# A change to a kernel

A Trainium2 kernel in raw Bass. Each change is traced through the code before it is run; then its result is given, and at the end why.

## The inputs

From the reference program:

~~~python
kernel_name = 'mk_xattn_ffn_d4_seqx_r8_e4fb69'
~~~

The reference program's inputs, by name, type and shape:

~~~text
x: float32 [64, 64, 128]
ctx_768: float32 [64, 64, 96]
L0_xattn_Wq: float32 [128, 1024]
L0_xattn_Wk: float32 [96, 1024]
L0_xattn_Wv: float32 [96, 1024]
L0_xattn_Wo: float32 [1024, 128]
L0_xattn_bo: float32 [128]
L0_ffn_w1: float32 [8, 128, 352]
L0_ffn_w3: float32 [8, 128, 352]
L0_ffn_w2: float32 [8, 352, 128]
L1_xattn_W_d2v: float32 [128, 96]
L1_xattn_b_d2v: float32 [128]
L1_xattn_W_img: float32 [128, 128]
L1_xattn_b_img: float32 [128]
L1_xattn_W_txt: float32 [128, 128]
L1_xattn_b_txt: float32 [128]
L1_xattn_W_att0: float32 [64, 128]
L1_xattn_b_att0: float32 [64]
L1_xattn_W_att1: float32 [64, 128]
L1_xattn_b_att1: float32 [64]
L1_xattn_W_f1: float32 [512, 256]
L1_xattn_b_f1: float32 [512]
L1_xattn_W_f2: float32 [128, 512]
L1_xattn_b_f2: float32 [128]
L1_ffn_W1: float32 [512, 128]
L1_ffn_b1: float32 [512]
L1_ffn_W2: float32 [128, 512]
L1_ffn_b2: float32 [128]
L2_xattn_wq: float32 [128, 128]
L2_xattn_bq: float32 [128]
L2_xattn_wk: float32 [96, 128]
L2_xattn_bk: float32 [128]
L2_xattn_wv: float32 [96, 128]
L2_xattn_bv: float32 [128]
L2_xattn_wo: float32 [128, 128]
L2_xattn_bo: float32 [128]
L2_ffn_w_ln1: float32 [128]
L2_ffn_w_ln2: float32 [128]
L2_ffn_W_kvd: float32 [128, 32]
L2_ffn_W_qd: float32 [128, 32]
L2_ffn_W_ku: float32 [32, 64]
L2_ffn_W_qu: float32 [32, 64]
L2_ffn_W_vu: float32 [32, 128]
L2_ffn_W_ropeq: float32 [32, 64]
L2_ffn_W_ropek: float32 [128, 64]
L2_ffn_W_o: float32 [128, 128]
L2_ffn_Wg_s: float32 [128, 128]
L2_ffn_Wu_s: float32 [128, 128]
L2_ffn_Wd_s: float32 [128, 128]
L2_ffn_Wg_r: float32 [7, 128, 128]
L2_ffn_Wu_r: float32 [7, 128, 128]
L2_ffn_Wd_r: float32 [7, 128, 128]
L2_ffn_W_router: float32 [128, 7]
L2_ffn_routing_bias: float32 [7]
L3_xattn_Wq: float32 [128, 1024]
L3_xattn_Wk: float32 [96, 1024]
L3_xattn_Wv: float32 [96, 1024]
L3_xattn_Wo: float32 [1024, 128]
L3_xattn_bo: float32 [128]
L3_ffn_W1: float32 [8, 128, 512]
L3_ffn_b1: float32 [8, 512]
L3_ffn_W2: float32 [8, 512, 128]
L3_ffn_b2: float32 [8, 128]
L3_ffn_Wr: float32 [128, 8]
L3_ffn_br: float32 [8]
~~~

## The kernel

This version passes the check below. Parts that the changes do not touch are left out, as marked.

~~~python
from contextlib import ExitStack
import concourse.bass as bass
from concourse import mybir
F32 = mybir.dt.float32
BF16 = mybir.dt.bfloat16
ALU = mybir.AluOpType
ACT = mybir.ActivationFunctionType
AX = mybir.AxisListType
RMAX = bass.bass_isa.ReduceOp.max
RADD = bass.bass_isa.ReduceOp.add
P = 128
D = 128
C = 96
BATCH, SEQ = 64, 64
# ... lines 15 to 25 left out
    def new(cls, nc, name):
        sem = nc.alloc_semaphore(name)
        cls.live.append(sem)
        return sem
# ... lines 30 to 35 left out
def after(eng, sem, count):
    if not isinstance(count, int) or count > 0:
        eng.wait_ge(sem, count)
# ... lines 39 to 51 left out
        def sb(name, shape, dt=F32):
            return ctx.enter_context(nc.sbuf_tensor(name, shape, dt))
        self.x = sb("x", [P, TILES, D])
        self.ctxT = sb("ctxT", [C + 1, TOK])
# ... lines 56 to 60 left out
        self.tmp = sb("tmp", [P, TILES])
# ... lines 62 to 65 left out
        self.ones = sb("ones", [P, P])
# ... lines 67 to 69 left out
        self.ps = [ctx.enter_context(nc.psum_tensor(f"bank{2 * i}_{2 * i + 1}", [P, 2, 512], F32))
                   for i in range(3)]
        self.r6 = ctx.enter_context(nc.psum_tensor("bank6", [P, 512], F32))
# ... lines 73 to 77 left out
        sem = self.load_even if side == "even" else self.load_odd
# ... lines 79 to 83 left out
    def __init__(self, nc, ctx, tag):
        self.chain = Signals.new(nc, f"{tag}_stat_step")
        self.root = Signals.new(nc, f"{tag}_root_ready")
        self.ready = Signals.new(nc, f"{tag}_rstd_ready")
def norm_stats_vector(dve, k, n, rms=False):
    me, mo = k.stats[:, :, 1], k.stats[:, :, 4]
    step = 0
    def link(ins):
        nonlocal step
        step += 1
        ins.then_inc(n.chain, 1)
        dve.wait_ge(n.chain, step)
# ... lines 96 to 117 left out
def norm_root_scalar(act, k, n, rms=False):
    act.wait_ge(n.chain, RMS_STEPS if rms else NORM_STEPS)
    act.activation(k.tmp2[:, :], k.var[:, :], ACT.Sqrt,
                   bias=0.0 if rms else k.eps[:, 0:1]).then_inc(n.root, 1)
# ... lines 122 to 127 left out
        self.k, self.kc, self.vc, self.scale = k, kc, vc, scale
        def sb(name, shape, dt=F32):
            return ctx.enter_context(nc.sbuf_tensor(f"{tag}_{name}", shape, dt))
        def sem(name):
            return Signals.new(nc, f"{tag}_{name}")
# ... lines 133 to 145 left out
        self.norm = NormSems(nc, ctx, tag)
# ... lines 147 to 153 left out
        self.shifted = sem("shifted")
# ... lines 155 to 158 left out
        self.turned = sem("turned")
# ... lines 160 to 164 left out
        self.updated = sem("updated")
        self.stats_done = sem("stats_done")
# ... lines 167 to 184 left out
        last = pe.transpose(a.T[:, p // 4, (p % 4) * P:(p % 4 + 1) * P],
                            a.prob[s % 2][:, 2 * p:2 * p + 2, :].rearrange("p h k -> p (h k)"),
                            a.k.ident[:, :])
# ... lines 188 to 203 left out
        last = pe.matmul(a.k.r6[:, 0:D], a.oT[:, h, :], a.wo[:, h, :], start=h == 0,
                         stop=h == H - 1 and bias is None)
    if bias is not None:
        last = pe.matmul(a.k.r6[:, 0:D], a.k.ones[0:1, :], bias, start=False, stop=True)
# ... lines 208 to 211 left out
        last = pe.transpose(a.k.r7[:, j * P:(j + 1) * P], a.xn[par][:, j, :], a.k.ident[:, :])
# ... lines 213 to 266 left out
        last = normalise(dve, a.k, a.xn[par][:, j:j + 1, :], m * 2 + j)
    last.then_inc(a.xn_ready, 1)
def copy_xnT_scalar(act, a, m, par, before=None):
# ... lines 270 to 275 left out
    def sb(name, shape):
        return ctx.enter_context(k.nc.sbuf_tensor(f"{tag}_{name}", shape, F32))
    class Fold:
        m = sb("m", [D, H, C])
        turned = [sb(f"turned{i}", [P, D + 2 * C]) for i in range(2)]
# ... lines 281 to 284 left out
        w_ready = Signals.new(k.nc, f"{tag}_w_ready")
# ... lines 286 to 299 left out
    wq, wk, wv, wo, _ = wide_weights(k)
# ... lines 301 to 369 left out
        bias = wide_weights(k)[4]
# ... lines 371 to 487 left out
QUAD = 4 * P
QUADS = TOK // QUAD
def linked(eng, sem):
    count = [0]
    def link(ins):
        count[0] += 1
        ins.then_inc(sem, 1)
        eng.wait_ge(sem, count[0])
    return link
# ... lines 497 to 499 left out
    def __init__(self, k, ctx, tag, rms=False, weight=None, xnT=None, xn_all=None):
        def sb(name, shape):
            return ctx.enter_context(k.nc.sbuf_tensor(f"{tag}_{name}", shape, F32))
        def sem(name):
            return Signals.new(k.nc, f"{tag}_{name}")
        self.k, self.rms, self.weight = k, rms, weight
        self.xnT = sb("xnT", [D, TOK]) if xnT is None else xnT
        self.groups = 2 if xn_all is None else QUADS
        self.xn = [sb(f"xn{i}", [P, 4, D]) for i in range(2)] if xn_all is None else [
            xn_all[:, 4 * n:4 * n + 4, :] for n in range(QUADS)]
        self.norm = NormSems(k.nc, ctx, tag)
        self.xn_ready = sem("xn_ready")
        self.turned = sem("turned")
        self.ready = sem("xnT_ready")
    def vector(self, dve):
        k = self.k
        norm_stats_vector(dve, k, self.norm, self.rms)
        for n in range(QUADS):
            if self.groups == 2:
                after(dve, self.turned, n - 1)
            for j in range(4):
                if self.rms:
                    last = dve.tensor_scalar(self.xn[n % self.groups][:, j, :], k.x[:, 4 * n + j, :],
                                             k.rstd[:, 4 * n + j:4 * n + j + 1], None, ALU.mult)
                else:
                    last = normalise(dve, k, self.xn[n % self.groups][:, j:j + 1, :], 4 * n + j)
            last.then_inc(self.xn_ready, 1)
    def tensor(self, pe, n):
        pe.wait_ge(self.xn_ready, n + 1)
        after(pe, self.ready, n - 1)
        bank = (self.k.r6, self.k.r7)[n % 2]
        for j in range(4):
            last = pe.transpose(bank[:, j * P:(j + 1) * P], self.xn[n % self.groups][:, j, :],
                                self.k.ident[:, :])
        last.then_inc(self.turned, 1)
# ... lines 535 to 551 left out
    w1, w3, w2 = ffn0_weights(k)
# ... lines 553 to 557 left out
def ffn0(k, load_next):
    nc = k.nc
    with ExitStack() as ctx:
        def sb(name, shape):
            return ctx.enter_context(nc.sbuf_tensor(f"l0f_{name}", shape, F32))
        def sem(name):
            return Signals.new(nc, f"l0f_{name}")
        tr = Turned(k, ctx, "l0f")
        w1, w3, w2 = ffn0_weights(k)
        gated = [sb(f"gated{i}", [P, QUAD]) for i in range(2)]
        hidden = [sb(f"hidden{i}", [P, QUAD]) for i in range(2)]
        gate_done, up_done = sem("gate_done"), sem("up_done")
        gated_ready, hidden_ready = sem("gated_ready"), sem("hidden_ready")
        down_done, down_ready = sem("down_done"), sem("down_ready")
        back_done, updated, stats_done = sem("back_done"), sem("updated"), sem("stats_done")
# ... lines 573 to 632 left out
        def _(dve):
# ... lines 634 to 640 left out
            for n in range(QUADS):
                dve.wait_ge(back_done, n + 1)
                xq = k.x[:, 4 * n:4 * n + 4, :].rearrange("p a d -> p (a d)")
# ... lines 644 to 648 left out
class Experts:
    def __init__(self, k, ctx, tag, xnT, experts, up, down, gated, bias1=None, bias2=None, weight=None):
        def sb(name, shape):
            return ctx.enter_context(k.nc.sbuf_tensor(f"{tag}_{name}", shape, F32))
        def sem(name):
            return Signals.new(k.nc, f"{tag}_{name}")
        self.k, self.xnT, self.experts, self.up, self.down = k, xnT, experts, up, down
        self.gated, self.bias1, self.bias2, self.weight = gated, bias1, bias2, weight
        self.chunks = 1 if gated else 4
        self.hidden = [sb(f"hidden{i}", [P, self.chunks, GT]) for i in range(2)]
        if gated:
            self.silu = [sb(f"silu{i}", [P, GT]) for i in range(2)]
            self.silu_ready = sem("silu_ready")
        self.up_done = sem("up_done")
        self.hidden_ready = sem("hidden_ready")
        self.down_done = sem("down_done")
        self.added = sem("added")
        self.stats_done = sem("stats_done")
    def loop(self, eng, unit):
        E = self.experts
        def pair(g0, static):
# ... lines 670 to 685 left out
    def tensor(self, pe):
        E = self.experts
        self.up_tensor(pe, 0, 0, 0, 0)
        def unit(v, g, e, par):
# ... lines 690 to 700 left out
            last.then_inc(self.down_done, 1)
        self.loop(pe, unit)
    def scalar(self, act):
        def unit(v, g, e, par):
# ... lines 705 to 712 left out
            for c in range(4):
                last = act.activation(self.hidden[par][:, c, :],
                                      banks[:, c // 2, (c % 2) * GT:(c % 2 + 1) * GT], ACT.Gelu,
                                      bias=self.bias1[:, 4 * e + c:4 * e + c + 1])
            last.then_inc(self.hidden_ready, 1)
        self.loop(act, unit)
    def vector(self, dve):
        k, E = self.k, self.experts
        def multiply(v, par):
# ... lines 722 to 724 left out
            dve.tensor_tensor(self.hidden[par][:, 0, :], self.silu[par][:, :], k.ps[par][:, 1, 0:GT],
                              ALU.mult).then_inc(self.hidden_ready, 1)
        if self.gated:
            multiply(0, 0)
        def unit(v, g, e, par):
            if self.gated and not (isinstance(v, int) and v == GROUPS * E - 1):
                multiply(v + 1, 1 - par)
            dve.wait_ge(self.down_done, v + 1)
# ... lines 733 to 737 left out
            else:
                for j in range(2):
                    xt = k.x[:, bass.ds(g * 2 + j, 1), :].rearrange("p a d -> p (a d)")
                    w = self.weight[:, bass.ds((g * 2 + j) * 8 + e, 1)]
                    last = dve.scalar_tensor_tensor(xt, k.ps[2][:, par, j * D:(j + 1) * D], w, xt,
                                                    ALU.mult, ALU.add)
                last.then_inc(self.added, 1)
            if e == E - 1:
# ... lines 746 to 748 left out
                        k.stats[:, bass.ds(g * 2 + j, 1), :].rearrange("p a d -> p (a d)"),
                        k.x[:, bass.ds(g * 2 + j, 1), :].rearrange("p a d -> p (a d)"))
# ... lines 751 to 784 stand in the diff
    return (w[:, 0:512].rearrange("p (c n) -> p c n", n=D), w[:, 512:1024],
            w[:, 1024:1028], w[0:1, 1028:1028 + D])
def load_ffn1(sp, k):
    w1, w2, b1, b2 = ffn1_weights(k)
    d = k.dram
    k.load(sp, "odd", w1, d["L1_ffn_W1"].rearrange("(c p) n -> p c n", p=P))
    k.load(sp, "odd", w2, d["L1_ffn_W2"])
# ... lines 792 to 794 left out
def ffn1(k, load_next):
    nc = k.nc
    with ExitStack() as ctx:
        def sb(name, shape):
            return ctx.enter_context(nc.sbuf_tensor(f"l1f_{name}", shape, F32))
        def sem(name):
            return Signals.new(nc, f"l1f_{name}")
        tr = Turned(k, ctx, "l1f")
        w1, w2, b1, b2 = ffn1_weights(k)
# ... lines 804 to 811 stand in the diff
        block = ctx.enter_context(nc.Block())
        @block.sync
        def _(sp):
# ... lines 815 to 824 stand in the diff
                last.then_inc(turned, 1)
# ... lines 826 to 828 left out
            pe.wait_ge(copied, 2)
            ex.tensor(pe)
        @block.scalar
        def _(act):
            norm_root_scalar(act, k, tr.norm)
            act.wait_ge(turned, 2)
            act.copy(up[:, 0, :], k.ps[0][:, 0, :]).then_inc(copied, 1)
            act.copy(down[:, 0, :, :].rearrange("p c n -> p (c n)"), k.ps[0][:, 1, :]).then_inc(copied, 1)
            for n in range(QUADS):
                tr.scalar(act, n)
# ... lines 839 to 849 stand in the diff
    def __init__(self, k, ctx, tag, experts):
        def sb(name, shape):
            return ctx.enter_context(k.nc.sbuf_tensor(f"{tag}_{name}", shape, F32))
        def sem(name):
            return Signals.new(k.nc, f"{tag}_{name}")
        self.k, self.E = k, experts
        self.index = sb("index", [P, TILES, experts])
        self.score = sb("score", [P, TILES, experts])
        self.soft = sb("soft", [P, TILES, experts])
        self.cand = sb("cand", [P, TILES, experts])
        self.hot = [sb(f"hot{i}", [P, TILES, experts]) for i in range(2)]
        self.top = [sb(f"top{i}", [P, TILES]) for i in range(2)]
        self.first = sb("first", [P, TILES])
        self.weight = sb("weight", [P, TILES * 8])
        self.index_ready = sem("index_ready")
        self.scored = sem("scored")
        self.ready = sem("score_ready")
        self.soft_ready = sem("soft_ready")
        self.step = sem("route_step")
        self.done = sem("routed")
    def tensor(self, pe, xnT, w, bias):
        for t in range(TILES):
            out = self.k.ps[2][:, 0, t * self.E:(t + 1) * self.E]
            pe.matmul(out, xnT[:, t * P:(t + 1) * P], w, start=True, stop=False)
            last = pe.matmul(out, self.k.ones[0:1, :], bias, start=False, stop=True)
        last.then_inc(self.scored, 1)
# ... lines 876 to 897 left out
def load_ffn3(sp, k):
    w1, w2, wr, br = ffn3_weights(k)
# ... lines 900 to 913 left out
class Places:
    def __init__(self, k, ctx, ro):
        def sb(name, shape, dt=F32):
            return ctx.enter_context(k.nc.sbuf_tensor(f"place_{name}", shape, dt))
        def sem(name):
            return Signals.new(k.nc, f"place_{name}")
        self.k, self.ro = k, ro
        self.before = sb("before", [P, P])
        self.not_first = sb("not_first", [P, E3, TILES])
        self.slot_index = sb("slot_index", [1, SLOTS, E3 - 1])
        self.count = sb("count", [P, E3, TILES])
# ... lines 925 to 949 left out
    def tensor(self, pe):
        pe.wait_ge(self.consts, 3)
        pe.wait_ge(self.chosen, 1)
        hot = self.ro.hot[0][:, :, :].rearrange("p t e -> p (t e)")
        n = TILES * E3
        pe.matmul(self.k.ps[2][:, 0, 0:n], self.before[:, :], hot, start=True, stop=True)
        pe.matmul(self.k.ps[2][:, 1, 0:n], self.k.ones[:, :], hot, start=True, stop=True).then_inc(
            self.counted, 1)
# ... lines 958 to 987 left out
def ffn3(k, out):
    nc = k.nc
    with ExitStack() as ctx:
        def sb(name, shape):
            return ctx.enter_context(nc.sbuf_tensor(f"l3f_{name}", shape, F32))
        def sem(name):
            return Signals.new(nc, f"l3f_{name}")
        w1, w2, wr, br = ffn3_weights(k)
# ... lines 996 to 999 left out
        rows = [sb(f"rows{i}", [P, D]) for i in range(4)]
        results = sb("results", [P, SLOTS, D])
        xsT = [sb(f"xsT{i}", [D, P]) for i in range(2)]
        hidden = [sb(f"hidden{i}", [P, F3]) for i in range(4)]
# ... lines 1004 to 1006 left out
        tr = Turned(k, ctx, "l3f", xn_all=xn)
# ... lines 1008 to 1013 left out
        up_done, biased, hidden_ready = sem("up_done"), sem("biased"), sem("hidden_ready")
        hidden_turned, hiddenT_ready = sem("hidden_turned"), sem("hiddenT_ready")
        down_done, result_ready, results_out = sem("down_done"), sem("result_ready"), sem("results_out")
        gathered = [sem(f"gathered{i}") for i in range(4)]
        updated, x_out = sem("updated"), sem("x_out")
# ... lines 1019 to 1137 left out
        def _(dve):
# ... lines 1139 to 1153 left out
            def bias(j, s):
# ... lines 1155 to 1164 left out
            def result(j, s):
                e = pl.of_slot(dve, j)
                dve.wait_ge(down_done, j + 1)
# ... lines 1168 to 1181 left out
            for n in range(4):
# ... lines 1183 to 1186 left out
                last.then_inc(updated, 1)
ROUND = 1.5 * 2.0 ** 23
F1X = 512
LINEARS = ("d2v", "img", "txt", "att0", "att1", "f1", "f2")
# ... lines 1191 to 1193 left out
    for name, rows, n in (("d2v", D, C), ("img", D, D), ("txt", D, D), ("att0", 64, D), ("att1", 64, D),
                          ("f1", D, 4 * 2 * D), ("f2", D, F1X), ("b_d2v", D, 1), ("b_img", D, 1),
                          ("b_txt", D, 1), ("b_att0", D, 1), ("b_att1", D, 1), ("b_f1", D, 4),
                          ("b_f2", 1, D)):
# ... lines 1198 to 1215 left out
class Rounding:
    INPUTS = ("ctx", "vis", "img", "x", "cat", "h")
    def __init__(self, k, tag, sb):
        self.k = k
        n = len(self.INPUTS)
        self.parts = sb("parts", [P, n, 32])
        self.peak = sb("peak", [P, n])
        self.top = sb("top", [P, n])
        self.scale = sb("scale", [P, n])
        self.inverse = sb("inverse", [P, n])
        self.out_scale = sb("out_scale", [P, 8])
# ... lines 1227 to 1232 stand in the diff
        return dve.tensor_reduce(self.parts[0:value.shape[0], i, n:n + 1], value, AX.X, ALU.max,
                                 apply_absolute_value=True)
    def scale_vector(self, dve, link, name, count, linears, w_scale):
        i = self.INPUTS.index(name)
        dve.tensor_reduce(self.peak[:, i:i + 1], self.parts[:, i, 0:count], AX.X, ALU.max).then_inc(
# ... lines 1238 to 1240 left out
        link(dve.tensor_scalar(self.scale[:, i:i + 1], self.top[:, i:i + 1], 1e-8, 1.0 / 127.0, ALU.max,
                               ALU.mult))
        link(dve.reciprocal(self.inverse[:, i:i + 1], self.scale[:, i:i + 1]))
        for name in linears:
# ... lines 1245 to 1260 stand in the diff
    loaded = k.loads["even"]
    with ExitStack() as outer:
        def keep(name, shape, dt=F32):
            return outer.enter_context(nc.sbuf_tensor(f"l1x_{name}", shape, dt))
        w_scale = keep("w_scale", [P, 8])
        f1T = keep("f1T", [P, 2, F1X], BF16)
        f2T = keep("f2T", [P, 4, D], BF16)
# ... lines 1268 to 1274 stand in the diff
            def sb(name, shape, dt=F32):
                return ctx.enter_context(nc.sbuf_tensor(f"l1x_{name}", shape, dt))
# ... lines 1277 to 1283 stand in the diff
                  for name in ("d2v", "img", "txt", "att0", "att1")}
            prob = [sb(f"prob{i}", [P, 4, SEQ]) for i in range(2)]
            padded = [sb(f"padded{i}", [P, 4, P]) for i in range(2)]
            probT = [sb(f"probT{i}", [P, 4, P]) for i in range(2)]
# ... lines 1288 to 1294 stand in the diff
            ready = {n: sem(f"{n}_ready") for n in names}
            round_ready = {n: sem(f"{n}_rounded") for n in ("ctx", "vis", "img", "x")}
            scored, top_ready, shifted = sem("scored"), sem("top_ready"), sem("shifted")
            exp_ready, total_ready, share_ready = sem("exp_ready"), sem("total_ready"), sem("share_ready")
            prob_ready, turned, probT_ready = sem("prob_ready"), sem("turned"), sem("probT_ready")
# ... lines 1300 to 1303 left out
            def quad(n):
                return slice(n * QUAD, (n + 1) * QUAD)
            @block.sync
            def _(sp):
# ... lines 1308 to 1316 stand in the diff
                for i, name in enumerate(("att0", "att1")):
                    for part in range(2):
# ... lines 1319 to 1328 left out
                last.then_inc(w_turned, 1)
                for n in range(QUADS):
                    tr.tensor(pe, n)
                pe.wait_ge(w_ready, 7)
                for name, src, banks in (("vis", "ctx", k.ps[0]), ("img", "vis", k.ps[1])):
                    rows, weight = (C, wT["d2v"]) if name == "vis" else (D, wT["img"])
                    for n in range(QUADS):
                        pe.wait_ge(round_ready[src], n + 1)
# ... lines 1337 to 1339 left out
                for n in range(QUADS):
                    pe.wait_ge(round_ready["img"], n + 1)
# ... lines 1342 to 1345 left out
                for n in range(QUADS):
                    pe.wait_ge(round_ready["x"], n + 1)
                    after(pe, ready["txt"], n - 1)
                    pe.matmul(k.ps[2][:, n % 2, :], wT["txt"][:, :], rounded[:, quad(n)], start=True,
                              stop=True).then_inc(done["txt"], 1)
                pe.wait_ge(ready["txt"], QUADS)
# ... lines 1352 to 1372 left out
                def turn(v):
# ... lines 1374 to 1378 left out
                    last.then_inc(turned, 1)
# ... lines 1380 to 1391 left out
                for v in range(len(units)):
# ... lines 1393 to 1395 left out
                        turn_keys(v + 1)
                        turn(v + 1)
# ... lines 1398 to 1404 stand in the diff
                act.copy(wT["txt"][:, :], k.ps[0][:, 0, 2 * D:3 * D]).then_inc(w_ready, 1)
                for j in range(2):
# ... lines 1407 to 1412 stand in the diff
                    i = LINEARS.index(linear)
                    for n in range(QUADS):
                        act.wait_ge(done[name], n + 1)
# ... lines 1416 to 1421 stand in the diff
                        act.wait_ge(done["key"], 2 * n + j + 1)
# ... lines 1423 to 1428 stand in the diff
                    act.activation(fused[:, quad(n)], k.ps[2][:, n % 2, :], ACT.Identity, bias=w["b_txt"],
                                   scale=rn.out_scale[:, i:i + 1]).then_inc(ready["txt"], 1)
                def copy_tokens(v):
                    act.wait_ge(keys_turned, v + 1)
                    after(act, weighed, v - 1)
                    act.copy(tokens[v % 2][:, :, :].rearrange("p a n -> p (a n)"), k.ps[2][:, 0, :]).then_inc(
                        tokens_ready, 1)
                def exp(v):
                    act.wait_ge(shifted, v + 1)
                    act.activation(prob[v % 2][:, :, :], prob[v % 2][:, :, :], ACT.Exp,
                                   scale=float(D) ** -0.5).then_inc(exp_ready, 1)
                def copy_probT(v):
                    act.wait_ge(turned, v + 1)
# ... lines 1442 to 1453 left out
                        copy_probT(v + 1)
            @block.vector
# ... lines 1456 to 1484 stand in the diff
                    link(dve.tensor_reduce(average[:, 8 * n:8 * n + 8],
                                           img[:, quad(n)].rearrange("p (b s) -> p b s", s=SEQ), AX.X,
                                           ALU.add))
# ... lines 1488 to 1504 stand in the diff
                    scores = k.ps[0][:, i, 0:4 * SEQ].rearrange("p (a n) -> p a n", n=SEQ)
                    dve.tensor_reduce(top[i][:, :], scores, AX.X, ALU.max).then_inc(top_ready, 1)
                    dve.wait_ge(top_ready, v + 1)
                    after(dve, prob_ready, 2 * v - 2)
                    dve.tensor_tensor(prob[i][:, :, :], scores, spread(top[i][:, :], SEQ),
                                      ALU.subtract).then_inc(shifted, 1)
                def divide(v):
                    i = v % 2
                    dve.wait_ge(exp_ready, v + 1)
                    dve.tensor_reduce(total[i][:, :], prob[i][:, :, :], AX.X, ALU.add).then_inc(total_ready, 1)
# ... lines 1515 to 1532 left out
            def _(pool):
# ... lines 1534 to 1537 left out
                for v in range(len(units)):
                    pool.wait_ge(share_ready, v + 1)
                    after(pool, turned, v - 1)
                    for b in range(2):
                        rows = slice(b * SEQ, (b + 1) * SEQ)
                        pool.tensor_tensor(padded[v % 2][rows, :, rows], prob[v % 2][rows, :, :],
                                           spread(share[v % 2][rows, :], SEQ), ALU.mult).then_inc(prob_ready, 1)
        with ExitStack() as ctx:
            def sb(name, shape, dt=F32):
                return ctx.enter_context(nc.sbuf_tensor(f"l1y_{name}", shape, dt))
# ... lines 1548 to 1559 stand in the diff
            def quad(n):
# ... lines 1561 to 1569 stand in the diff
                    avg = rounded_average[:, 8 * n:8 * n + 8].rearrange("p (b a) -> p b a", a=1).to_broadcast(
                        [P, 8, SEQ])
                    for pair in range(2):
                        after(pe, hidden_ready, 2 * n - 1 + pair)
                        for i in range(2):
                            cols = slice((2 * pair + i) * P, (2 * pair + i + 1) * P)
                            out = k.ps[pair][:, i, :]
                            pe.matmul(out, f1T[:, 0, cols], rounded[:, quad(n)], start=True, stop=False)
                            last = pe.matmul(out, f1T[:, 1, cols], avg, start=False, stop=True)
# ... lines 1579 to 1585 stand in the diff
                                             rounded_h[n % 2][:, c, j * P:(j + 1) * P], f2T[:, c, :],
                                             start=c == 0, stop=c == 3)
                    last.then_inc(down_done, 1)
# ... lines 1589 to 1595 stand in the diff
                        act.wait_ge(up_done, 2 * n + pair + 1)
                        for i in range(2):
                            c = 2 * pair + i
# ... lines 1599 to 1641 stand in the diff
                        last.then_inc(stats_done, 1)
# ... lines 1643 to 1648 stand in the diff
    def __init__(self, k, ctx, tag):
        def sb(name, shape):
            return ctx.enter_context(k.nc.sbuf_tensor(f"{tag}_{name}", shape, F32))
        self.q = k.odd[:, 4352:4352 + TOK]
        self.k = sb("k_all", [D, TOK])
        self.v = sb("v_all", [P, BATCH, VCOLS])
        self.own = sb("own", [P, H])
        self.parity = sb("parity", [P, 16])
        self.masks_in = Signals.new(k.nc, f"{tag}_masks_in")
        self.ones_ready = Signals.new(k.nc, f"{tag}_ones_ready")
# ... lines 1659 to 1661 left out
    def ones_gpsimd(self, pool):
        v = self.v[:, :, :].rearrange("p b (c n) -> p (b c) n", n=PAIR)
        for half_at in range(2):
            rows = slice(half_at * SEQ, (half_at + 1) * SEQ)
            for par in range(2):
                pool.memset(v[rows, :, 16 + par:17 + par], 1.0 if par == half_at else 0.0).then_inc(
# ... lines 1668 to 1672 left out
def narrow_attention(k, tag, nw, wo, bias, mask, load_next):
    nc = k.nc
    scale = 8.0 ** -0.5
    own_dve = 4
    with ExitStack() as ctx:
        def sb(name, shape):
            return ctx.enter_context(nc.sbuf_tensor(f"{tag}_{name}", shape, F32))
        def sem(name):
            return Signals.new(nc, f"{tag}_{name}")
# ... lines 1682 to 1693 left out
        scored, top_ready, shifted = sem("scored"), sem("top_ready"), sem("shifted")
        exp_ready, turned, probT_ready = sem("exp_ready"), sem("turned"), sem("probT_ready")
        weighed, share_ready, heads_ready = sem("weighed"), sem("share_ready"), sem("heads_ready")
        heads_turned, headsT_ready = sem("heads_turned"), sem("headsT_ready")
        projected, updated, stats_done = sem("projected"), sem("updated"), sem("stats_done")
        block = ctx.enter_context(nc.Block())
        AHEAD = 2
        def own(eng, u, s, hs, ready):
# ... lines 1702 to 1704 left out
            eng.tensor_tensor(keys[s % 2][:, hs, :], kt, spread(nw.own[:, hs], P), ALU.mult).then_inc(ready, 1)
# ... lines 1706 to 1709 left out
        def _(pe):
            def scores(u, s):
# ... lines 1712 to 1718 left out
                for j in range(2):
                    for b in range(2):
                        rows = slice(b * SEQ, (b + 1) * SEQ)
# ... lines 1722 to 1733 left out
            def weigh(t, s):
# ... lines 1735 to 1737 left out
                for p in range(H // 2):
                    for b in range(2):
                        rows = slice(b * SEQ, (b + 1) * SEQ)
# ... lines 1741 to 1756 left out
            def slot(t, s):
# ... lines 1758 to 1760 left out
                before = not (isinstance(t, int) and t == 0)
# ... lines 1762 to 1874 left out
            def sem(name):
                return Signals.new(nc, f"l2x_{name}")
# ... lines 1877 to 1940 left out
    for name, rows, n in (("kvd", D, L2), ("qd", D, L2), ("ku", L2, 64), ("qu", L2, 64), ("vu", L2, D),
                          ("ropeq", L2, 64), ("ropek", D, 64), ("o", D, D), ("router", D, 8),
                          ("ln1", D, 1), ("ln2", D, 1), ("bias", 1, 8)):
# ... lines 1944 to 1967 left out
    _, _, w = ffn2_weights(k)
# ... lines 1969 to 1973 left out
            def sb(name, shape):
                return ctx.enter_context(nc.sbuf_tensor(f"mla_{name}", shape, F32))
            def sem(name):
                return Signals.new(nc, f"mla_{name}")
# ... lines 1978 to 2104 left out
        tr = Turned(k, ctx, "l2f", rms=True, weight=w["ln2"])
# ... lines 2106 to 2157 left out
        norm = NormSems(nc, ctx, "l2n")
        y_ready = Signals.new(nc, "l2n_y_ready")
        stats_done = Signals.new(nc, "l2n_stats_done")
# ... lines 2161 to 2177 left out
        updated = Signals.new(nc, "l2e_updated")
        stats_done = Signals.new(nc, "l2e_stats_done")
# ... lines 2180 to 2220 left out
        def sem(name):
            return Signals.new(nc, name)
# ... lines 2223 to 2286 left out
        Signals.live = []
# ... lines 2288 to 2311 left out
    for name, value in {**inputs, **shape_constants()}.items():
# ... lines 2313 to 2320 left out
~~~

## The check

Each version is built for the chip and then run in the instruction-level simulator with its race detector on. The run must end, and the outputs must be finite and agree with the reference within bounds. A version can fail by a data race, a semaphore race, a deadlock, NaN or inf, wrong values, a read of memory that it has not written, or a refusal by the build. The simulator fills memory that was never written with NaN and refuses most reads of bytes that still belong to an earlier tile.

## Change 1, to the kernel above

~~~diff
--- before.py
+++ after.py
@@ -751,34 +751,45 @@
                 last.then_inc(self.stats_done, 1)
         self.loop(dve, unit)
 class Ternary:
-    def __init__(self, k, ctx, tag, floor, width):
+    def __init__(self, k, ctx, tag, floor, weights):
         def sb(name, shape):
             return ctx.enter_context(k.nc.sbuf_tensor(f"{tag}_{name}", shape, F32))
-        self.k, self.floor = k, floor
-        self.sums = sb("tern_sums", [P, 1])
-        self.scale = sb("tern_scale", [P, 1])
-        self.cut = sb("tern_cut", [P, 2])
-        self.low = sb("tern_low", [P, width])
+        self.k, self.floor, self.weights = k, floor, weights
+        self.sums = sb("tern_sums", [P, len(weights)])
+        self.cut = sb("tern_cut", [P, 2, len(weights)])
+        self.low = [sb(f"tern_low{i}", [P, w.shape[1]]) for i, w in enumerate(weights)]
         self.sums_ready = Signals.new(k.nc, f"{tag}_tern_sums")
         self.total_done = Signals.new(k.nc, f"{tag}_tern_total")
-        self.step = Signals.new(k.nc, f"{tag}_tern_step")
-        self.count = 0
-    def tensor(self, pe, rows):
-        self.count += 1
-        pe.wait_ge(self.sums_ready, self.count)
-        pe.matmul(self.k.ps[2][:, 1, 0:1], self.k.ones[0:rows, :], self.sums[0:rows, :], start=True,
+        self.made = Signals.new(k.nc, f"{tag}_tern_made")
+    def tensor(self, pe):
+        pe.wait_ge(self.sums_ready, 1)
+        pe.matmul(self.k.ps[2][:, 1, 0:len(self.weights)], self.k.ones[:, :], self.sums[:, :], start=True,
                   stop=True).then_inc(self.total_done, 1)
-def ternary_vector(dve, tn, nth, link, w, out, size, scale_out):
-    rows, n = w.shape
-    dve.tensor_reduce(tn.sums[0:rows, :], w, AX.X, ALU.add, apply_absolute_value=True).then_inc(
-        tn.sums_ready, 1)
-    dve.wait_ge(tn.total_done, nth + 1)
-    link(dve.tensor_scalar(scale_out, tn.k.ps[2][:, 1, 0:1], 1.0 / size, tn.floor, ALU.mult, ALU.max))
-    link(dve.tensor_scalar(tn.cut[:, 0:1], scale_out, 0.5, None, ALU.mult))
-    link(dve.tensor_scalar(tn.cut[:, 1:2], scale_out, -0.5, None, ALU.mult))
-    link(dve.tensor_scalar(tn.low[0:rows, 0:n], w, tn.cut[0:rows, 1:2], None, ALU.is_lt))
-    link(dve.scalar_tensor_tensor(out, w, tn.cut[0:rows, 0:1], tn.low[0:rows, 0:n], ALU.is_gt,
-                                  ALU.subtract))
+    def vector(self, dve, link, scales):
+        n = len(self.weights)
+        link(dve.memset(self.sums[:, :], 0.0))
+        for i, w in enumerate(self.weights):
+            last = dve.tensor_reduce(self.sums[0:w.shape[0], i:i + 1], w, AX.X, ALU.add,
+                                     apply_absolute_value=True)
+        last.then_inc(self.sums_ready, 1)
+        dve.wait_ge(self.total_done, 1)
+        for i, w in enumerate(self.weights):
+            last = dve.tensor_scalar(scales[:, i:i + 1], self.k.ps[2][:, 1, i:i + 1],
+                                     1.0 / (w.shape[0] * w.shape[1]),
+                                     self.floor, ALU.mult, ALU.max)
+        link(last)
+        for i, factor in enumerate((0.5, -0.5)):
+            last = dve.tensor_scalar(self.cut[:, i, :], scales[:, 0:n], factor, None, ALU.mult)
+        link(last)
+        for i, w in enumerate(self.weights):
+            rows = w.shape[0]
+            last = dve.tensor_scalar(self.low[i][0:rows, :], w, self.cut[0:rows, 1, i:i + 1], None, ALU.is_lt)
+        link(last)
+        for i, w in enumerate(self.weights):
+            rows = w.shape[0]
+            last = dve.scalar_tensor_tensor(w, w, self.cut[0:rows, 0, i:i + 1], self.low[i][0:rows, :],
+                                            ALU.is_gt, ALU.subtract)
+        last.then_inc(self.made, 1)
 F1 = 512
 def ffn1_weights(k):
     w = k.odd
@@ -804,8 +815,9 @@
         up = sb("up", [D, 1, F1])
         down = sb("down", [P, 1, 4, D])
         scales = sb("scales", [P, 2])
-        tn = Ternary(k, ctx, "l1f", 1e-8, F1)
-        turned, copied, made = sem("weights_turned"), sem("weights_ready"), sem("ternary_made")
+        weights = (w1.rearrange("p c n -> p (c n)"), w2)
+        tn = Ternary(k, ctx, "l1f", 1e-8, weights)
+        step, turned, copied = sem("step"), sem("weights_turned"), sem("weights_ready")
         ex = Experts(k, ctx, "l1f", tr.xnT, 1, up, down, False, bias1=b1,
                      bias2=b2.rearrange("p (e n) -> p e n", e=1))
         loaded = k.loads["odd"]
@@ -815,10 +827,9 @@
             load_next(sp)
         @block.tensor
         def _(pe):
-            tn.tensor(pe, P)
-            tn.tensor(pe, P)
-            for i, w in enumerate((w1.rearrange("p c n -> p (c n)"), w2)):
-                pe.wait_ge(made, i + 1)
+            tn.tensor(pe)
+            pe.wait_ge(tn.made, 1)
+            for i, w in enumerate(weights):
                 for c in range(4):
                     last = pe.transpose(k.ps[0][:, i, c * P:(c + 1) * P], w[:, c * P:(c + 1) * P],
                                         k.ident[:, :])
@@ -839,11 +850,9 @@
             ex.scalar(act)
         @block.vector
         def _(dve):
-            link = linked(dve, tn.step)
+            link = linked(dve, step)
             dve.wait_ge(k.load_odd, loaded)
-            for i, w in enumerate((w1.rearrange("p c n -> p (c n)"), w2)):
-                ternary_vector(dve, tn, i, link, w, w, F1 * D, scales[:, i:i + 1])
-                dve.sem_inc(made, 1)
+            tn.vector(dve, link, scales)
             tr.vector(dve)
             ex.vector(dve)
 class Router:
@@ -1227,6 +1236,12 @@
         self.peaks_ready = Signals.new(k.nc, f"{tag}_round_peaks")
         self.top_ready = Signals.new(k.nc, f"{tag}_round_top")
         self.step = Signals.new(k.nc, f"{tag}_scale_step")
+        self.round = sb("round", [P, 1])
+        self.tmp = [sb(f"round_tmp{i}", [P, QUAD]) for i in range(2)]
+        self.scaled = Signals.new(k.nc, f"{tag}_scaled")
+        self.shifted = {}
+        for name in self.INPUTS:
+            self.shifted[name] = Signals.new(k.nc, f"{tag}_shifted_{name}")
         self.done = 0
     def peak_vector(self, dve, name, n, value):
         i = self.INPUTS.index(name)
@@ -1245,16 +1260,20 @@
             j = LINEARS.index(name)
             link(dve.tensor_tensor(self.out_scale[:, j:j + 1], self.scale[:, i:i + 1],
                                    w_scale[:, j:j + 1], ALU.mult))
+        dve.sem_inc(self.scaled, 1)
     def gpsimd(self, pool, names):
         for n, name in enumerate(names):
             i = self.INPUTS.index(name)
             pool.wait_ge(self.peaks_ready, n + 1)
             pool.partition_all_reduce(self.top[:, i:i + 1], self.peak[:, i:i + 1], P, RMAX).then_inc(
                 self.top_ready, 1)
-    def round_vector(self, dve, link, name, out, value, tmp):
+    def shift_scalar(self, act, name, out, value):
         i, rows = self.INPUTS.index(name), value.shape[0]
-        link(dve.tensor_scalar(tmp, value, self.inverse[0:rows, i:i + 1], ROUND, ALU.mult, ALU.add))
-        return dve.tensor_scalar(out, tmp, -ROUND, 127.0, ALU.add, ALU.min)
+        act.activation(out, value, ACT.Identity, bias=self.round[0:rows, :],
+                       scale=self.inverse[0:rows, i:i + 1]).then_inc(self.shifted[name], 1)
+    def round_vector(self, dve, name, n, out, shifted):
+        dve.wait_ge(self.shifted[name], n + 1)
+        return dve.tensor_scalar(out, shifted, -ROUND, 127.0, ALU.add, ALU.min)
 def attention1(k, load_next):
     nc = k.nc
     w = attention1_weights(k)
@@ -1268,7 +1287,6 @@
         rounded = keep("rounded", [P, TOK], BF16)
         average = keep("average", [P, BATCH])
         rounded_average = keep("rounded_average", [P, BATCH], BF16)
-        tmp = keep("tmp", [P, QUAD])
         rn = Rounding(k, "l1x", keep)
         fused = keep("fused", [D, TOK])
         with ExitStack() as ctx:
@@ -1277,7 +1295,7 @@
             def sem(name):
                 return Signals.new(nc, f"l1x_{name}_")
             tr = Turned(k, ctx, "l1x", xnT=fused)
-            tn = Ternary(k, ctx, "l1x", 1e-5, 4 * 2 * D)
+            tn = Ternary(k, ctx, "l1x", 1e-5, [w[name] for name in LINEARS])
             keys = [sb(f"keysT{j}", [D, TOK]) for j in range(2)]
             vis, img = keys
             wT = {name: sb(f"{name}T", [C if name == "d2v" else D, D], BF16)
@@ -1288,7 +1306,7 @@
             tokens = [sb(f"tokens{i}", [P, 4, P]) for i in range(2)]
             top, total, share = ([sb(f"{n}{i}", [P, 4]) for i in range(2)] for n in ("top", "total", "share"))
             zeroed = sem("zeroed")
-            made, w_turned, w_ready = sem("made"), sem("w_turned"), sem("w_ready")
+            w_turned, w_ready = sem("w_turned"), sem("w_ready")
             step = sem("step")
             names = ("vis", "img", "key", "txt")
             done = {n: sem(f"{n}_done") for n in names}
@@ -1308,9 +1326,8 @@
                 load_next(sp)
             @block.tensor
             def _(pe):
-                for _ in LINEARS:
-                    tn.tensor(pe, P)
-                pe.wait_ge(made, len(LINEARS))
+                tn.tensor(pe)
+                pe.wait_ge(tn.made, 1)
                 for i, name in enumerate(("d2v", "img", "txt")):
                     n = C if name == "d2v" else D
                     pe.transpose(k.ps[0][0:n, 0, i * D:(i + 1) * D], w[name], k.ident[:, :])
@@ -1398,7 +1415,6 @@
                     weigh(v)
             @block.scalar
             def _(act):
-                norm_root_scalar(act, k, tr.norm)
                 act.wait_ge(w_turned, 1)
                 act.copy(wT["d2v"][:, :], k.ps[0][0:C, 0, 0:D]).then_inc(w_ready, 1)
                 act.copy(wT["img"][:, :], k.ps[0][:, 0, D:2 * D]).then_inc(w_ready, 1)
@@ -1407,6 +1423,17 @@
                     act.copy(wT[f"att{j}"][:, :], k.ps[0][:, 1, j * D:(j + 1) * D]).then_inc(w_ready, 1)
                 act.copy(f1T[:, :, :], k.ps[1][:, :, :]).then_inc(w_ready, 1)
                 act.copy(f2T[:, :, :].rearrange("p c n -> p (c n)"), k.ps[2][:, 0, :]).then_inc(w_ready, 1)
+                def shift(nth, name, value, before):
+                    act.wait_ge(rn.scaled, nth)
+                    rows = value.shape[0]
+                    for n in range(QUADS):
+                        if n >= 2:
+                            act.wait_ge(round_ready[name], n - 1)
+                        elif before is not None:
+                            act.wait_ge(round_ready[before], QUADS - 1 + n)
+                        rn.shift_scalar(act, name, rn.tmp[n % 2][0:rows, :], value[:, quad(n)])
+                shift(1, "ctx", k.ctxT[0:C, :], None)
+                norm_root_scalar(act, k, tr.norm)
                 for n in range(QUADS):
                     tr.scalar(act, n)
                 for name, out, linear, banks in (("vis", vis, "d2v", k.ps[0]), ("img", img, "img", k.ps[1])):
@@ -1416,6 +1443,7 @@
                         act.activation(out[:, quad(n)], banks[:, n % 2, :], ACT.Identity,
                                        bias=w[f"b_{linear}"], scale=rn.out_scale[:, i:i + 1]).then_inc(
                                            ready[name], 1)
+                    shift(2 if name == "vis" else 3, name, out, "ctx" if name == "vis" else "vis")
                 for n in range(QUADS):
                     for j in range(2):
                         i = LINEARS.index(f"att{j}")
@@ -1423,6 +1451,7 @@
                         act.activation(keys[j][:, quad(n)], k.ps[j][:, n % 2, :], ACT.Identity,
                                        bias=w[f"b_att{j}"], scale=rn.out_scale[:, i:i + 1]).then_inc(
                                            ready["key"], 1)
+                shift(4, "x", fused, "img")
                 i = LINEARS.index("txt")
                 for n in range(QUADS):
                     act.wait_ge(done["txt"], n + 1)
@@ -1456,29 +1485,22 @@
             def _(dve):
                 link = linked(dve, step)
                 dve.wait_ge(k.load_even, loaded)
-                sizes = {"d2v": D * C, "img": D * D, "txt": D * D, "att0": 64 * D, "att1": 64 * D,
-                         "f1": F1X * 2 * D, "f2": F1X * D}
-                for i, name in enumerate(LINEARS):
-                    ternary_vector(dve, tn, i, link, w[name], w[name], sizes[name], w_scale[:, i:i + 1])
-                    dve.sem_inc(made, 1)
-                    if name == "txt":
-                        link(dve.memset(tn.sums[:, :], 0.0))
+                tn.vector(dve, link, w_scale)
+                link(dve.memset(rn.round[:, :], ROUND))
                 link(dve.memset(rn.parts[:, :, :], 0.0))
                 link(rn.peak_vector(dve, "ctx", 0, k.ctxT[0:C, :]))
                 rn.scale_vector(dve, link, "ctx", 1, ("d2v",), w_scale)
                 for n in range(QUADS):
-                    rn.round_vector(dve, link, "ctx", rounded[0:C, quad(n)], k.ctxT[0:C, quad(n)],
-                                    tmp[0:C, :]).then_inc(round_ready["ctx"], 1)
-                    dve.wait_ge(round_ready["ctx"], n + 1)
+                    rn.round_vector(dve, "ctx", n, rounded[0:C, quad(n)], rn.tmp[n % 2][0:C, :]).then_inc(
+                        round_ready["ctx"], 1)
                 tr.vector(dve)
                 for n in range(QUADS):
                     dve.wait_ge(ready["vis"], n + 1)
                     link(rn.peak_vector(dve, "vis", n, vis[:, quad(n)]))
                 rn.scale_vector(dve, link, "vis", QUADS, ("img",), w_scale)
                 for n in range(QUADS):
-                    rn.round_vector(dve, link, "vis", rounded[:, quad(n)], vis[:, quad(n)],
-                                    tmp[:, :]).then_inc(round_ready["vis"], 1)
-                    dve.wait_ge(round_ready["vis"], n + 1)
+                    rn.round_vector(dve, "vis", n, rounded[:, quad(n)], rn.tmp[n % 2][:, :]).then_inc(
+                        round_ready["vis"], 1)
                 for n in range(QUADS):
                     dve.wait_ge(ready["img"], n + 1)
                     link(rn.peak_vector(dve, "img", n, img[:, quad(n)]))
@@ -1488,17 +1510,15 @@
                 link(dve.tensor_scalar(average[:, :], average[:, :], 1.0 / SEQ, None, ALU.mult))
                 rn.scale_vector(dve, link, "img", QUADS, ("att0", "att1"), w_scale)
                 for n in range(QUADS):
-                    rn.round_vector(dve, link, "img", rounded[:, quad(n)], img[:, quad(n)],
-                                    tmp[:, :]).then_inc(round_ready["img"], 1)
-                    dve.wait_ge(round_ready["img"], n + 1)
+                    rn.round_vector(dve, "img", n, rounded[:, quad(n)], rn.tmp[n % 2][:, :]).then_inc(
+                        round_ready["img"], 1)
                 dve.wait_ge(tr.ready, QUADS)
                 link(rn.peak_vector(dve, "x", 0, fused[:, :]))
                 rn.scale_vector(dve, link, "x", 1, ("txt",), w_scale)
                 for n in range(QUADS):
                     dve.wait_ge(done["key"], 2 * n + 2)
-                    rn.round_vector(dve, link, "x", rounded[:, quad(n)], fused[:, quad(n)],
-                                    tmp[:, :]).then_inc(round_ready["x"], 1)
-                    dve.wait_ge(round_ready["x"], n + 1)
+                    rn.round_vector(dve, "x", n, rounded[:, quad(n)], rn.tmp[n % 2][:, :]).then_inc(
+                        round_ready["x"], 1)
                 def softmax(v):
                     i = v % 2
                     dve.wait_ge(scored, v + 1)
@@ -1548,12 +1568,15 @@
             def sem(name):
                 return Signals.new(nc, f"l1y_{name}")
             hidden = sb("hidden", [P, 4, TOK])
-            bias = sb("bias", [P, 4, D])
+            shifted_average = sb("shifted_average", [P, BATCH])
+            bias = sb("bias", [P, D])
             step, cat_rounded, average_rounded = sem("step"), sem("cat_rounded"), sem("average_rounded")
             up_done, hidden_ready, h_rounded = sem("up_done"), sem("hidden_ready"), sem("h_rounded")
-            down_done, scaled, updated, stats_done = sem("down_done"), sem("scaled"), sem("updated"), sem("stats_done")
+            down_done, updated, stats_done = sem("down_done"), sem("updated"), sem("stats_done")
+            biased = sem("biased")
             bias_done, bias_ready = sem("bias_done"), sem("bias_ready")
             rn.peaks_ready, rn.top_ready, rn.done = sem("peaks_ready"), sem("top_ready"), 0
+            rn.scaled = sem("scaled_")
             rounded_h = [rounded[:, i * 4 * QUAD:(i + 1) * 4 * QUAD].rearrange("p (c n) -> p c n", c=4)
                          for i in range(2)]
             block = ctx.enter_context(nc.Block())
@@ -1561,9 +1584,7 @@
                 return slice(n * QUAD, (n + 1) * QUAD)
             @block.tensor
             def _(pe):
-                for j in range(4):
-                    last = pe.matmul(k.r6[:, j * D:(j + 1) * D], k.ones[0:1, :], w["b_f2"], start=True, stop=True)
-                last.then_inc(bias_done, 1)
+                pe.matmul(k.r6[:, 0:D], k.ones[0:1, :], w["b_f2"], start=True, stop=True).then_inc(bias_done, 1)
                 pe.wait_ge(average_rounded, 1)
                 for n in range(QUADS):
                     pe.wait_ge(cat_rounded, n + 1)
@@ -1579,7 +1600,7 @@
                         last.then_inc(up_done, 1)
                 for n in range(QUADS):
                     pe.wait_ge(h_rounded, n + 1)
-                    after(pe, scaled, n - 1)
+                    after(pe, updated, n - 1)
                     for j in range(4):
                         for c in range(4):
                             last = pe.matmul(k.ps[2][:, n % 2, j * D:(j + 1) * D],
@@ -1589,7 +1610,12 @@
             @block.scalar
             def _(act):
                 act.wait_ge(bias_done, 1)
-                act.copy(bias[:, :, :].rearrange("p a n -> p (a n)"), k.r6[:, :]).then_inc(bias_ready, 1)
+                act.copy(bias[:, :], k.r6[:, 0:D]).then_inc(bias_ready, 1)
+                act.wait_ge(rn.scaled, 1)
+                rn.shift_scalar(act, "cat", shifted_average[:, :], average[:, :])
+                for n in range(QUADS):
+                    after(act, cat_rounded, n - 1)
+                    rn.shift_scalar(act, "cat", rn.tmp[n % 2][:, :], fused[:, quad(n)])
                 s = LINEARS.index("f1")
                 for n in range(QUADS):
                     for pair in range(2):
@@ -1599,43 +1625,41 @@
                             last = act.activation(hidden[:, c, quad(n)], k.ps[pair][:, i, :], ACT.Relu,
                                                   bias=w["b_f1"][:, c:c + 1], scale=rn.out_scale[:, s:s + 1])
                         last.then_inc(hidden_ready, 1)
+                act.wait_ge(rn.scaled, 2)
+                for n in range(QUADS):
+                    rn.shift_scalar(act, "h", hidden[:, :, quad(n)], hidden[:, :, quad(n)])
             @block.vector
             def _(dve):
                 link = linked(dve, step)
                 link(rn.peak_vector(dve, "cat", 0, fused[:, :]))
                 link(rn.peak_vector(dve, "cat", 1, average[:, :]))
                 rn.scale_vector(dve, link, "cat", 2, ("f1",), w_scale)
-                rn.round_vector(dve, link, "cat", rounded_average[:, :], average[:, :],
-                                tmp[:, 0:BATCH]).then_inc(average_rounded, 1)
-                dve.wait_ge(average_rounded, 1)
-                for n in range(QUADS):
-                    rn.round_vector(dve, link, "cat", rounded[:, quad(n)], fused[:, quad(n)],
-                                    tmp[:, :]).then_inc(cat_rounded, 1)
-                    dve.wait_ge(cat_rounded, n + 1)
+                rn.round_vector(dve, "cat", 0, rounded_average[:, :], shifted_average[:, :]).then_inc(
+                    average_rounded, 1)
+                for n in range(QUADS):
+                    rn.round_vector(dve, "cat", n + 1, rounded[:, quad(n)], rn.tmp[n % 2][:, :]).then_inc(
+                        cat_rounded, 1)
                 for n in range(QUADS):
                     for pair in range(2):
                         dve.wait_ge(hidden_ready, 2 * n + pair + 1)
                         for i in range(2):
-                            link(rn.peak_vector(dve, "h", 4 * n + 2 * pair + i,
-                                                hidden[:, 2 * pair + i, quad(n)]))
+                            last = rn.peak_vector(dve, "h", 4 * n + 2 * pair + i,
+                                                  hidden[:, 2 * pair + i, quad(n)])
+                link(last)
                 rn.scale_vector(dve, link, "h", 32, ("f2",), w_scale)
-                dve.wait_ge(bias_ready, 1)
+                dve.wait_ge(biased, QUADS)
                 s = LINEARS.index("f2")
                 for n in range(QUADS + 1):
                     if n < QUADS:
                         after(dve, down_done, n - 1)
-                        last = rn.round_vector(dve, link, "h", rounded_h[n % 2], hidden[:, :, quad(n)],
-                                               hidden[:, :, quad(n)])
-                        last.then_inc(h_rounded, 1)
+                        rn.round_vector(dve, "h", n, rounded_h[n % 2], hidden[:, :, quad(n)]).then_inc(
+                            h_rounded, 1)
                     if n >= 1:
                         m = n - 1
                         dve.wait_ge(down_done, m + 1)
-                        dve.scalar_tensor_tensor(tmp[:, :], k.ps[2][:, m % 2, :], rn.out_scale[:, s:s + 1],
-                                                 bias[:, :, :].rearrange("p a n -> p (a n)"), ALU.mult,
-                                                 ALU.add).then_inc(scaled, 1)
-                        dve.wait_ge(scaled, m + 1)
                         xq = k.x[:, 4 * m:4 * m + 4, :].rearrange("p a d -> p (a d)")
-                        dve.tensor_tensor(xq, xq, tmp[:, :], ALU.add).then_inc(updated, 1)
+                        dve.scalar_tensor_tensor(xq, k.ps[2][:, m % 2, :], rn.out_scale[:, s:s + 1], xq,
+                                                 ALU.mult, ALU.add).then_inc(updated, 1)
                         dve.wait_ge(updated, m + 1)
                         for j in range(4):
                             last = dve.bn_stats(k.stats[:, 4 * m + j, :], k.x[:, 4 * m + j, :])
@@ -1643,6 +1667,11 @@
             @block.gpsimd
             def _(pool):
                 rn.gpsimd(pool, ("cat", "h"))
+                pool.wait_ge(bias_ready, 1)
+                bias4 = bias[:, :].rearrange("p (a n) -> p a n", a=1).to_broadcast([P, 4, D])
+                for n in range(QUADS):
+                    xq = k.x[:, 4 * n:4 * n + 4, :]
+                    pool.tensor_tensor(xq, xq, bias4, ALU.add).then_inc(biased, 1)
 PAIR = 18
 VCOLS = H // 2 * PAIR
 class Narrow:
~~~

### Trace

1. The hunks in order, with TOK = 4096, QUAD = 512, QUADS = 8.
- `Ternary`: one batched `tensor`/`vector`; buffers `sums [P,n]`, `cut [P,2,n]`, a `low` list; semaphore `made`; bank `ps[2][:, 1, 0:n]`.
- `ffn1`: `weights` tuple, `step` semaphore, one wait on `tn.made`.
- `Rounding`: `round`, two `tmp`, `scaled`, six `shifted` semaphores; the first half of rounding moves to ScalarE.
- `attention1`, first scope: `shift` on ScalarE for ctx, vis, img, x; `norm_root_scalar` moves later; VectorE rounds from `rn.tmp[n % 2]`.
- Second scope: `bias` becomes `[P, D]`; adds `shifted_average`, `biased` and a new `rn.scaled`; `updated` replaces `scaled` as the gate on `ps[2]`; gpsimd adds the bias to `k.x`; `hidden` is shifted in place.

2. Ternary sums. Attention weights `att0` and `att1` have 64 rows, yet the matmul contracts all 128 rows of `sums`. Is anything unwritten or stale there? `link(dve.memset(self.sums[:, :], 0.0))` completes before the seven reduces, so rows 64..127 of columns 3 and 4 are zero. Only the last reduce increments `sums_ready`; the Trainium skill's PSUM page states that VectorE's queue is strict FIFO, so the earlier reduces precede it. The matmul output is [128,7] in one bank, with `start=True`.

3. Divisors. The old sizes were f1 512·2·128 = 131072, f2 65536, d2v 128·96 and att 64·128. The new `w.shape[0] * w.shape[1]` gives 128·1024, 128·512, 128·96 and 64·128. In `ffn1` both weights give 128·512 = 65536, equal to F1·D. These agree.

4. Chain in `vector`: scales, `link(last)`, cuts, `link(last)`, lows, `link(last)`, then the in-place ternary writes. Every read of a linked group comes after the wait on its last member. Each weight has its own `low[i]`, so no overwrite occurs between them. The final op increments `made` on completion, and PE transposes only after `pe.wait_ge(tn.made, 1)`. Could PE write bank `ps[2][:, 1]` while VectorE reads it? PE's next work follows `made`, which follows those reads.

5. `dve.sem_inc(self.scaled, 1)` is a sequencer instruction, and such an increment is no completion signal by itself. Which engine instruction could still be in flight? In `scale_vector` the reciprocal and every `out_scale` product pass through `link`, which waits on the chain. `memset(rn.round)` was linked earlier too. Hence `inverse` and `round` have landed when ScalarE passes `act.wait_ge(rn.scaled, nth)`.

6. Two-slot `rn.tmp`, ctx. n=0 and n=1 write slots 0 and 1 with no wait. n=2 waits `round_ready["ctx"] >= 1`, meaning quad 0 has been read from slot 0. n=7 waits for 6, quad 5 in slot 1. VectorE's side waits `shifted >= n + 1`. For vis, n=0 waits `round_ready["ctx"] >= 7` (quad 6, slot 0) and n=1 waits for 8 (quad 7, slot 1). Img after vis and x after img follow the same numbers. Each slot is free when rewritten.

7. Can ScalarE and VectorE block each other? ScalarE copies weights, shifts ctx, then runs the norm root. VectorE rounds ctx and only then enters `tr.vector`, which needs the root. ctx rounding needs only ScalarE's shifts, so both reach the norm. vis: ScalarE finishes eight activations, VectorE takes the peaks and posts scaled = 2, then the shifts and rounds alternate. VectorE's rounds for ctx, vis and img wait on no PE semaphore. For x, ScalarE first finishes all key activations, so `done["key"]` is 16 and `wait_ge(done["key"], 2 * n + 2)` is met through n=7. PE's txt matmul at n=2 stalls on `ready["txt"]` until the shifts end, and the shifts do not depend on it. No cycle appears.

8. Moved reads. ScalarE now reads `img`, which aliases `keys[1]`. Its key activation for quad n overwrites that memory, but later on the same FIFO and only after `done["key"]`. `vis` is the same. `fused` is shifted for all eight quads before the txt activation writes it. ScalarE reading its own output in `shift` needs a completion: VectorE waited `ready[name]` or `tr.ready` before posting `scaled`, so the path is closed. `rounded` is overwritten for vis only after all eight `ready["vis"]`, hence after PE read the ctx values.

9. Operands. Identity takes `bias=self.round[0:rows, :]` and a [rows,1] scale. The skill's ScalarE page gives func(scale·in + bias) as one fused multiply-add with fp32 inside; ROUND = 1.5·2^23 then rounds to an integer. The product is no longer rounded separately, which can matter only next to a tie. `rows` is 96 for ctx, and `tmp[0:96]` matches.

10. Second scope, cat. The average gives shifted = 1, and VectorE round n=0 waits 1. Quad n gives n+2, and `round_vector(..., n + 1, ...)` waits n+2. ScalarE at n=2 waits `cat_rounded >= 1`, slot 0 free; n=7 waits 6. `rn.scaled` is a fresh semaphore; `shifted["cat"]` and `["h"]` were not incremented before. All cat shifts run before the Relu loop while PE waits on `hidden_ready`, and rounding does not need PE.

11. h. Thirty-two peaks are taken, each pair linked through the last, and the final `link(last)` covers pair 15 before `scale_vector`. ScalarE waits `scaled >= 2` and shifts `hidden` in place: all peaks have read it by then. VectorE reads quad n after shifted n+1. `rounded_h` overwrites `rounded`, but `hidden_ready` = 16 implies every up matmul is finished.

12. Down loop. PE n=2 waits `updated >= 1`: m=0 has read bank 0. PE n=7 waits 6: m=5 has read bank 1. VectorE at iteration 2 waits `down_done >= 1` before rewriting `rounded_h[0]`. Iteration 8 handles only m=7. VectorE's read of bank m%2 never coincides with a PE write there. `scalar_tensor_tensor` has a single PSUM tensor input and writes `k.x` in SBUF.

13. `k.x` now has two writers. Pool waits `bias_ready`, adds the bias on eight quads and increments `biased` each time; VectorE executes `dve.wait_ge(biased, QUADS)` before its first touch. Does anything else in this block read `k.x` earlier? None of the printed lines does. Pool first serves cat and h, and VectorE waits only after `scale_vector("h")`, so Pool is not held. Every operand of the Pool add is in SBUF. `bias` is ScalarE's copy of `r6[:, 0:D]`, written by the single matmul, and the broadcast repeats it four times as the old copies did.

14. Space. The first scope's `low` grows from 4096 to 8576 bytes, while the second scope, holding the 64 KiB `hidden`, grows by under 1 KiB. The full total and the semaphore count (about seven more) depend on lines left out.

15. Nothing traced fails. The riskiest new access is gpsimd's update of `k.x` beside VectorE's, closed by `dve.wait_ge(biased, QUADS)`; next comes ScalarE's reuse of `rn.tmp`, closed by `act.wait_ge(round_ready[before], QUADS - 1 + n)`. The forecast is a pass, with residual risk in the unseen allocation totals.

Verdict before the run: it passes the check (chance of passing: 85 in 100).

### Result

The version passed the check.

## Why change 1 passed

A near version deadlocked:

~~~text
DeadlockException: Deadlock detected!
simulate(): machine quiescent with 54 timeline(s) still parked — deadlock:
  core 0 I-3061: parked on SemWait { wait: SyncWait { sync_type: semaphore, id: 115, ant_name: Some("l1x_xn_ready"), wait_mode: sem_ge_imm, wait_value: Some(1), wait_reg: None }, receive_overhead_ns: 29 }
  core 0 I-3641: parked on SemWait { wait: SyncWait { sync_type: semaphore, id: 112, ant_name: Some("l1x_stat_step"), wait_mode: sem_ge_imm, wait_value: Some(7), wait_reg: None }, receive_overhead_ns: 8 }
[cut]
~~~

From that version to this one:

~~~diff
--- before.py
+++ after.py
@@ -1416,5 +1416,4 @@
             @block.scalar
             def _(act):
-                norm_root_scalar(act, k, tr.norm)
                 act.wait_ge(w_turned, 1)
                 act.copy(wT["d2v"][:, :], k.ps[0][0:C, 0, 0:D]).then_inc(w_ready, 1)
@@ -1435,4 +1434,5 @@
                         rn.shift_scalar(act, name, rn.tmp[n % 2][0:rows, :], value[:, quad(n)])
                 shift(1, "ctx", k.ctxT[0:C, :], None)
+                norm_root_scalar(act, k, tr.norm)
                 for n in range(QUADS):
                     tr.scalar(act, n)
~~~

The easiest place to break was the order on ScalarE. ctx rounding is now split: VectorE's `round_vector` starts with `dve.wait_ge(self.shifted[name], n + 1)`, and only ScalarE's `shift(1, "ctx", k.ctxT[0:C, :], None)` raises that semaphore. VectorE enters `tr.vector(dve)`, which produces the norm statistics, only after the ctx rounds. ScalarE must therefore shift ctx before it waits for those statistics. The passing version does so: `norm_root_scalar(act, k, tr.norm)` stands after that `shift` call.

The near version has it first in the block. There ScalarE waits for `l1x_stat_step` to reach 7, as I-3641 in the message. It never issues the weight copies or shifts, so VectorE stays in the ctx rounds and never starts the statistics. PE gets past the weight transposes and stops in `tr.tensor` at `pe.wait_ge(self.xn_ready, n + 1)`, which is I-3061 on `l1x_xn_ready` >= 1. VectorE's own wait is not in the printed part of the message; that it is on `shifted` for ctx is likely, from the code.

The rule comes from the code and the message: waits on in-order engines must not form a cycle.

On a chip. No chip run of this version is shown, and a pass in the simulator leaves that open.

The trace in hindsight. Step 7 decided it: it orders the ctx shifts, the ctx rounds, the statistics and the root, the exact cycle of the near version. Step 15 nevertheless ranks `k.x` and `rn.tmp` as the riskiest accesses and does not name the moved root.

Step 11 is false in "each pair linked through the last": `link(last)` stands outside all three loops, so one link follows all 32 peaks. VectorE's in-order queue makes it cover them.

Step 14 left the space and semaphore totals open because lines are left out; the build's success settles both. Its figures recount correctly: 4096 to 8576 bytes, and a net seven more semaphores. Step 9's doubt about results next to a tie is settled only within the check's bounds.

To carry over. When half of a step moves from one in-order engine to another, list each engine's waits in issue order and check that the new producer does not stand behind a wait which its consumer meets only later.
